# A change to a kernel

A Trainium2 kernel in raw Bass. Each change is traced through the code before it is run; then its result is given, and at the end why.

## The inputs

From the reference program:

~~~python
kernel_name = 'mk_prb_d1_jaxref_r4_a3a1dd'
~~~

The reference program's inputs, by name, type and shape:

~~~text
L0_attn_x: float32 [2, 2048, 256]
L0_attn_Wqk_t: float32 [256, 256]
L0_attn_Wv_t: float32 [256, 256]
L0_attn_Wo_t: float32 [256, 256]
L0_attn_tau_t: float32 [16, 1, 1]
L0_attn_Wqk_c: float32 [256, 256]
L0_attn_Wv_c: float32 [256, 256]
L0_attn_Wo_c: float32 [256, 256]
L0_attn_tau_c: float32 [8, 1, 1]
L0_attn_ln1_w: float32 [256]
L0_attn_ln1_b: float32 [256]
L0_attn_ln2_w: float32 [256]
L0_attn_ln2_b: float32 [256]
L0_attn_gamma1: float32 [256]
L0_attn_gamma2: float32 [256]
L0_ffn_router_W: float32 [256, 8]
L0_ffn_router_b: float32 [8]
L0_ffn_W1: float32 [8, 256, 1024]
L0_ffn_b1: float32 [8, 1024]
L0_ffn_W2: float32 [8, 1024, 256]
L0_ffn_b2: float32 [8, 256]
~~~

## The kernel

This version passes the check below. Parts that the changes do not touch are left out, as marked.

~~~python
from contextlib import ExitStack
import numpy as np
import concourse.bass as bass
from concourse import mybir
F32 = mybir.dt.float32
F32R = mybir.dt.float32r
I32 = mybir.dt.int32
U32 = mybir.dt.uint32
ALU = mybir.AluOpType
ACT = mybir.ActivationFunctionType
AX = mybir.AxisListType
P = 128
EPS = 1e-5
def at_least(eng, sem, value):
    if isinstance(value, int) and value <= 0:
        return
    eng.wait_ge(sem, value)
def apart(eng):
    eng.nop(nofuse=True)
def build(nc, x, Wqk_t, Wv_t, Wo_t, tau_t, Wqk_c, Wv_c, Wo_c, tau_c, ln1_w, ln1_b, ln2_w, ln2_b,
          gamma1, gamma2, router_W, router_b, W1, b1, W2, b2, out):
    NB, S, D = x.shape
    H = tau_t.shape[0]
    CH = tau_c.shape[0]
    DH = D // H
    CD = D // CH
    NE, _, F = W1.shape
    KC = D // P
    FC = F // P
    TOK = NB * S
    TILES = TOK // P
    TB = S // P
    GT = 4
    GROUPS = TILES // GT
    GN = GT * P
    GB = GROUPS // NB
    HC = P // DH
# ... lines 38 to 44 left out
    q_parts = nc.dram_tensor("q_parts", [2, NB * D, S], F32).ap()
    w_parts = nc.dram_tensor("w_parts", [2, NB * H, S], F32).ap()
    x_slots = nc.dram_tensor("x_slots", [SLOT_TILES * P, D], F32).ap()
    y_slots = nc.dram_tensor("y_slots", [SLOT_TILES * P, D], F32).ap()
    xn_rows = nc.dram_tensor("xn_rows", [P, TILES, D], F32).ap()
    b1_cols = nc.dram_tensor("b1_cols", [NE, P, FC], F32).ap()
    with ExitStack() as ctx:
        def sb(name, shape, dt=F32):
            return ctx.enter_context(nc.sbuf_tensor(name, shape, dt))
        def sem(name):
            return ctx.enter_context(nc.semaphore(name))
        ps = ctx.enter_context(nc.psum_tensor("ps", [P, 8, 512], F32))
        XNW = sb("XNW", [P, 3 * 2 * KC * F])
        XN = XNW[:, 0:TILES * D].rearrange("p (t d) -> p t d", t=TILES)
        XN_REST = XNW[:, TILES * D:]
# ... lines 60 to 64 left out
        ident = sb("ident", [P, P])
# ... lines 66 to 69 left out
        wvcT = sb("wvcT", [P, KC, D])
        l1w = sb("l1w", [P, KC])
        l1b = sb("l1b", [P, KC])
# ... lines 73 to 90 left out
        rs_all = sb("rs_all", [P, 2, TILES])
        nmr = sb("nmr", [P, 2, GT])
        bq = sb("bq", [P, KC])
        bv = sb("bv", [P, D])
# ... lines 95 to 100 left out
        def views(area):
            at = [0]
            def take(shape, dt=F32):
                n = int(np.prod(shape))
                words = n if dt == F32 else n // 2
                v = area[:, at[0]:at[0] + words]
                at[0] += words
                assert at[0] <= area.shape[1], at[0]
                if dt != F32:
                    v = v.bitcast(dt)
                if len(shape) > 1:
                    names = "abcdef"[:len(shape)]
                    v = v.rearrange("p (" + " ".join(names) + ") -> p " + " ".join(names),
                                    **{k: s for k, s in zip(names, shape)})
                return v
            return take
        DEEP = 4
        probs = views(shared[:, :])([DEEP, S])
        take = views(shared[:, :])
        xng = take([2, GT, D])
        zg = take([2, GT, D])
        zT = take([2, KC, GN])
# ... lines 123 to 128 stand in the diff
        wvc = take([KC, D])
        take = views(early[:, :])
        xs = take([3, D])
        b2s = take([3, D])
        take = views(work[:, :])
        Vh = take([2, TB, VW])
        lent = take([2 * 2 * GN])
        wp = views(lent)([2, 2, GN])
        take_b = views(lent)
        osb = take_b([2, 512])
        hT = take_b([FC, P])
        rec = take([2, TB])
        scale = take([2])
        big = take([2 * S])
        take_b = views(big)
        qf = take_b([KC, GN])
        sq = take_b([KC, GN])
        qr = take_b([KC, GN])
        wf = take_b([GN])
        wr = take_b([GN])
        spare = take([3 * GN])
        take_b = views(spare)
        lg = take_b([TILES, NE])
# ... lines 152 to 154 left out
        cum = take_b([TILES, NE])
# ... lines 156 to 158 left out
        rw = take([KC, NE])
        rb = take([NE])
        s32 = take([4, TILES])
        s8 = take([6, NE])
        s8i = take([NE]).bitcast(I32)
        io_i = take([SLOT_TILES]).bitcast(I32)
        io_k = take([SLOT_TILES])
        ek = take([SLOT_TILES, NE])
        ek1 = take([SLOT_TILES])
        io_e = take([NE])
        io_ei = take([NE]).bitcast(I32)
        b1row = take([P])
# ... lines 171 to 182 stand in the diff
        w_rest_ready = sem("w_rest_ready")
        w_upper_ready = sem("w_upper_ready")
        rest_ready = sem("rest_ready")
        q2_ready = sem("q2_ready")
        dve_route_step = sem("dve_route_step")
# ... lines 188 to 192 left out
        xn_ready = sem("xn_ready")
        z_ready = sem("z_ready")
        xn_kept = [sem("xn_kept0"), sem("xn_kept1")]
        tr_ready = sem("tr_ready")
        tr_taken = sem("tr_taken")
        router_done = sem("router_done")
        q_ready = sem("q_ready")
        scales_made = sem("scales_made")
        q_taken = sem("q_taken")
        q_split = sem("q_split")
# ... lines 203 to 205 left out
        w_taken = sem("w_taken")
        w_split = sem("w_split")
        q_stored = [sem("q_stored0"), sem("q_stored1")]
        w_stored = [sem("w_stored0"), sem("w_stored1")]
        b1_turned = sem("b1_turned")
        b1_copied = sem("b1_copied")
        b1_stored = sem("b1_stored")
        lg_ready = sem("lg_ready")
# ... lines 214 to 224 left out
        HALF = P // 2
        AUX = 3 * DH
        ROWS = AUX + 4
        SPLIT = float(2 ** 12 + 1)
# ... lines 229 to 231 left out
        def fill_stack(sp, i, hh):
            r0 = i * 2 * DH + hh * DH
            w = w_parts[:, bass.ds(i * 2 + hh, 1), :].rearrange("c h n -> (c h) n")
            for r in range(2):
                at = r * HALF
                for k, part in enumerate((0, 0, 1)):
                    sp.dma_start(stat_raw[at + k * DH:at + (k + 1) * DH, hh], q_parts[part, bass.ds(r0, DH), :]
                                 ).then_inc(stack_loaded[hh], 16)
                for k, part in enumerate((0, 1, 0)):
                    sp.dma_start(mov_raw[at + k * DH:at + (k + 1) * DH, hh].rearrange("d (k n) -> d k n", k=2),
                                 q_parts[part, bass.ds(r0, DH), :].rearrange("d (k r n) -> d r k n", r=2, k=2)[:, r]
                                 ).then_inc(stack_loaded[hh], 16)
# ... lines 244 to 256 stand in the diff
            def _(sp):
                def load_x(G, par):
# ... lines 259 to 290 stand in the diff
                for G in (0, 1):
                    keep(G, G)
                    load_x(G + 2, G)
                    if G == 1:
# ... lines 295 to 324 stand in the diff
                nc.gpsimd.memset(zero, 0.0).then_inc(zero_made, 1)
                nc.gpsimd.memset(ident[:, :], 0.0)
                nc.gpsimd.memset(ones[:, :], 1.0)
                nc.gpsimd.memset(tri, 1.0)
                nc.gpsimd.memset(sel[:, 0:HC], -0.5)
                nc.gpsimd.memset(sel[:, HC:], 0.0)
# ... lines 331 to 334 left out
                nc.gpsimd.affine_select(out=ident[:, :], in_=ident[:, :], compare_op=ALU.not_equal, fill=1.0,
# ... lines 336 to 338 left out
                nc.gpsimd.affine_select(out=sel[:, 0:HC], in_=sel[:, 0:HC], compare_op=ALU.is_ge, fill=0.0,
                                        base=0, pattern=[[-DH, HC]], channel_multiplier=1)
# ... lines 341 to 352 left out
                nc.gpsimd.iota(io_ei, pattern=[[1, NE]], base=0, channel_multiplier=0).then_inc(pool_step, 1)
# ... lines 354 to 371 left out
                pool.wait_ge(v_taken, 2 * GB)
# ... lines 373 to 375 left out
            def _(dve):
                def stats_x(G, par):
# ... lines 378 to 390 left out
                    nc.vector.tensor_scalar(vv[:, par, 0], mv1[:, par, :, 1], EPS, None, ALU.add)
                    nc.vector.tensor_scalar(vv[:, par, 1], mv1[:, par, :, 1], 1.0 + EPS, EPS * EPS,
                                            ALU.mult, ALU.add).then_inc(var1_ready, 1)
                def make_z(G, par):
                    dve.wait_ge(rstd1_ready, G + 1)
                    at_least(dve, xn_ready, G - 1)
                    nc.vector.scalar_tensor_tensor(nmr[:, par], mv1[:, par, :, 0], -1.0,
                                                   rs_all[:, 0, bass.ds(G * GT, GT)], ALU.mult, ALU.mult
                                                   ).then_inc(neg_mean_ready, 1)
                    at_least(dve, tr_ready, 2 * (G - 1))
                    for t in range(GT):
# ... lines 402 to 436 stand in the diff
                nc.vector.tensor_scalar(tau_e[:, :], tau_e[:, :], 2.0 * QK_SCALE, None, ALU.mult).then_inc(scales_made, 1)
                group(1, 1)
                with dve.Fori(1, GROUPS // 2 - 1) as it:
                    for par in range(2):
# ... lines 441 to 459 stand in the diff
                    act.wait_ge(neg_mean_ready, G + 1)
                    at_least(act, xn_kept[par], 32 * (G // 2))
                    for t in range(GT):
                        last = nc.scalar.activation(xng[:, par, t], xg[:, par, t], ACT.Identity,
                                                    bias=nmr[:, par, t:t + 1],
                                                    scale=rs_all[:, 0, bass.ds(G * GT + t, 1)])
                    last.then_inc(xn_ready, 1)
                def take_turned(G, par, k):
                    act.wait_ge(tr_ready, 2 * G + k + 1)
                    if k == 0:
                        at_least(act, v_ready, 2 * (G - 1))
                    nc.scalar.copy(zT[:, par, k], ps[:, k]).then_inc(tr_taken, 1)
                def take_q(G, par):
                    for M in range(KC):
                        act.wait_ge(q_ready, 2 * G + M + 1)
                        if M == 0:
                            at_least(act, q_split, G)
                            at_least(act, w_ready, G)
                        nc.scalar.activation(sq[:, M], ps[:, 3 + M], ACT.Square, bias=bq[:, M:M + 1])
                        nc.scalar.activation(qf[:, M], ps[:, 3 + M], ACT.Identity, bias=bq[:, M:M + 1]
                                             ).then_inc(q_taken, 1)
                def take_v(G, k):
                    b, m0 = G // GB, (G % GB) * GT
                    act.wait_ge(v_ready, 2 * G + k + 1)
                    nc.scalar.copy(A_rows[:, bass.ds(b, 1), bass.ds(m0 + 2 * k, 2)].rearrange("p b m n -> p (b m n)"),
                                   ps[:, 5 + k]).then_inc(v_taken, 1)
                def take_w(G, par):
                    act.wait_ge(w_ready, G + 1)
                    at_least(act, w_split, G)
# ... lines 489 to 494 stand in the diff
                        take_turned(G + 1, 1 - par, 1)
# ... lines 496 to 527 stand in the diff
                    if k == 0:
                        pe.wait_ge(z_ready, G + 1)
                    at_least(pe, tr_taken, 2 * (G - 1) + k + 1)
                    for t in range(GT):
# ... lines 532 to 546 stand in the diff
                    for t in range(GT):
                        for c in range(KC):
                            last = nc.tensor.matmul(ps[:, 2, bass.ds((G * GT + t) * NE, NE)],
                                                    zT[:, par, c, t * P:(t + 1) * P], rw[:, c],
                                                    start=(c == 0), stop=(c == KC - 1))
                    last.then_inc(router_done, 1)
                def product_q(G, par):
                    pe.wait_ge(tr_taken, 2 * G + 2)
                    for M in range(KC):
                        at_least(pe, q_taken, 2 * (G - 1) + M + 1)
                        for c in range(KC):
                            last = nc.tensor.matmul(ps[:, 3 + M], wqk[:, c, M * P:(M + 1) * P], zT[:, par, c],
                                                    start=(c == 0), stop=(c == KC - 1))
                        last.then_inc(q_ready, 1)
                def product_v(G, par, k):
                    at_least(pe, v_taken, 2 * (G - 1) + k + 1)
                    for t in range(2):
                        for c in range(KC):
                            last = nc.tensor.matmul(ps[:, 5 + k, t * D:(t + 1) * D],
                                                    zT[:, par, c, (2 * k + t) * P:(2 * k + t + 1) * P], wv[:, c],
                                                    start=(c == 0), stop=(c == KC - 1))
# ... lines 568 to 580 stand in the diff
                    router(G, par)
                    product_v(G, par, 0)
                    product_v(G, par, 1)
                    product_w(G)
# ... lines 585 to 607 stand in the diff
        b1s = take([3, FC])
        take_s = views(spare)
        xsT = take_s([3, KC, P])
        ysb = take_s([3, D])
        PAIRS = NB * H // 2
# ... lines 613 to 617 left out
        AV, Y, RING = 4, 5, 6
# ... lines 619 to 662 left out
        def bank(i, k):
            first = 0 if isinstance(i, int) and i == 0 else 1
# ... lines 665 to 667 left out
        with nc.Block() as block:
            @block.sync
            def _(sp):
                def load_stack(i, hh):
                    at_least(sp, logits_ready, 2 * (STEPS * (i - 1) + TB * (hh + 1)))
                    fill_stack(sp, i, hh)
                def load_tile(i, tt):
                    n = 3 * (i - FIRST) + tt
                    at_least(sp, y_taken, n - 2)
                    e = sp.value_load(emap[0:1, bass.ds(n, 1)], min_val=0, max_val=NE - 1)
                    def get(dst, src):
                        sp.dma_start(dst, src).then_inc(tile_loaded[tt], 16)
                    get(xs[:, tt], x_slots[bass.ds(n * P, P), :])
                    get(w1s[:, tt], W1[bass.ds(e, 1)].rearrange("e (c p) f -> p (e c) f", p=P))
                    get(b1s[:, tt], b1_cols[bass.ds(e, 1)].rearrange("e p c -> (e p) c"))
                    get(w2s[:, tt], W2[bass.ds(e, 1)].rearrange("e (c p) n -> p (e c) n", p=P))
                    get(b2s[:, tt], b2[bass.ds(e, 1), :].broadcast_to([P, D]))
# ... lines 685 to 690 stand in the diff
                    sp.dma_start(dst[:, :], src.partition_broadcast(P)).then_inc(late_loaded, 16)
                for h in range(CH):
                    c, r = h // 4, h % 4
                    sp.dma_start(tauc[r * CD:(r + 1) * CD, c:c + 1],
                                 tau_c.rearrange("h a b -> h (a b)")[h:h + 1, :].broadcast_to([CD, 1])
                                 ).then_inc(late_loaded, 16)
                for par in range(2):
                    sp.wait_ge(q_stored[par], 2 * 16 * GROUPS // 2)
                    sp.wait_ge(w_stored[par], 2 * 16 * GROUPS // 2)
# ... lines 700 to 703 left out
                sp.wait_ge(b1_stored, 16)
                sp.wait_ge(scattered, 16 * TILES)
# ... lines 706 to 719 left out
                for tt, groups in ((0, (0, 1, 6, 7)), (1, (2, 3)), (2, (4, 5))):
                    sp.wait_ge(y_taken, 3 * (PAIRS - 1 - FIRST) + tt + 1)
                    for G in groups:
                        at = slice(G * GT, (G + 1) * GT)
                        sp.dma_start(XN[:, at], xn_rows[:, at]).then_inc(xn_back, 16)
            @block.gpsimd
            def _(pool):
# ... lines 727 to 730 left out
                def store_y(i, tt):
                    n = 3 * (i - FIRST) + tt
                    pool.wait_ge(y_taken, n + 1)
                    pool.dma_start(y_slots[bass.ds(n * P, P), :], ysb[:, tt]).then_inc(y_stored[tt], 16)
                pool.wait_ge(routed, 1)
                pool.wait_ge(slots_zeroed, 16)
                for par in range(2):
                    pool.wait_ge(xn_kept[par], 32 * GROUPS // 2)
                for t in range(TILES):
                    if t == TILES // 2:
                        copy_v(1, 0)
                    nc.gpsimd.indirect_dma_start(x_slots, bass.IndirectOffsetOnAxis(ap=pos_u[:, t:t + 1], axis=0),
                                                 XN[:, t], None).then_inc(scattered, 16)
# ... lines 744 to 747 left out
                with pool.Fori(FIRST, PAIRS - 1) as i:
# ... lines 749 to 758 left out
            def _(act):
                head_scale = act.alloc_register("head_scale")
                def body(i, route=False):
                    for s in range(STEPS):
                        g = STEPS * i + s
# ... lines 764 to 769 stand in the diff
                            act.wait_ge(logits_ready, 2 * g + half + 1)
                            if half == 0:
                                at_least(act, av_done, g - DEEP + 1)
                            nc.scalar.activation(probs[:, s % DEEP, half * 1024:(half + 1) * 1024],
                                                 ps[:, 2 * half:2 * half + 2].rearrange("p a b -> p (a b)"),
                                                 ACT.Exp, scale=head_scale
                                                 ).then_inc(probs_ready, 1)
                act.wait_ge(scales_made, 1)
                for par in range(2):
                    act.wait_ge(xn_kept[par], 32 * GROUPS // 2)
                body(0, route=True)
                with act.Fori(1, PAIRS) as i:
                    body(i)
            @block.vector
            def _(dve):
# ... lines 785 to 789 left out
                def norm(i, experts, use, hh, shift):
# ... lines 791 to 795 left out
                    nc.vector.reciprocal(r, t4[:, :, :, DH]).then_inc(rec_ready, 1)
# ... lines 797 to 812 left out
                def expert_body(i):
                    rounds = expert_plan()
                    use = use_numbers(rounds)
                    for n in range(ROUNDS):
# ... lines 817 to 820 left out
                        for u in rounds[n]:
# ... lines 822 to 830 left out
                            else:
# ... lines 832 to 835 left out
                                else:
                                    nc.vector.tensor_scalar(hT[:, b], ps[:, bank(i, k), 0:P], b1s[:, a, b:b + 1], 0.0,
                                                            ALU.add, ALU.max).then_inc(ring_taken, 1)
# ... lines 839 to 841 left out
                    ins.then_inc(dve_route_step, 1)
                    dve.wait_ge(dve_route_step, n[0])
                def over_experts(v):
                    return v.unsqueeze(2).broadcast_to([P, TILES, NE])
# ... lines 846 to 854 stand in the diff
                mark(nc.vector.tensor_tensor(ex, ex, over_experts(sm), ALU.mult))
                mark(nc.vector.tensor_reduce(gate[:, :], ex, AX.X, ALU.max))
                mark(nc.vector.tensor_tensor(lg, ex, over_experts(gate[:, :]), ALU.is_equal))
                dve.wait_ge(consts_made, 1)
                dve.wait_ge(iota_rows, 1)
                mark(nc.vector.tensor_scalar(s8[:, 0], io_e, float(NE), None, ALU.add))
                mark(nc.vector.scalar_tensor_tensor(lg, lg, -float(NE), over_tiles(s8[:, 0]), ALU.mult, ALU.add))
                mark(nc.vector.tensor_reduce(idx, lg, AX.X, ALU.min))
                nc.vector.tensor_tensor(mask, over_tiles(io_e), over_experts(idx), ALU.is_equal).then_inc(mask_ready, 1)
                dve.wait_ge(ranks_ready, 1)
                mark(nc.vector.tensor_copy(cnt, ps[:, Y, TILES * NE:2 * TILES * NE].rearrange("p (t e) -> p t e", e=NE)))
                for e in range(NE):
                    last = nc.vector.tensor_tensor_scan(cum[:, :, e], ones[:, 0:TILES], cnt[:, :, e], 0.0,
                                                        ALU.mult, ALU.add)
# ... lines 869 to 902 left out
            def _(pe):
                def logits(i, s):
# ... lines 905 to 908 left out
                    for half in range(2):
                        at_least(pe, probs_ready, 2 * g + half - 1)
                        for r in range(2):
                            rows = slice(r * HALF, r * HALF + ROWS)
# ... lines 913 to 928 left out
                def turn_o(i, k, hh, shift):
                    pe.wait_ge(o_copied, 2 * (i + shift) + hh + 1)
                    for c in range(4):
                        last = nc.tensor.transpose(ps[:, bank(i, k), c * P:(c + 1) * P],
                                                   osb[:, hh, c * P:(c + 1) * P], ident[:, :])
                    last.then_inc(ring_ready, 1)
                def plain_body(i, route=False):
                    uses = plain_plan(i)
                    use = use_numbers(uses)
                    for s in range(STEPS):
                        if s + 1 < STEPS:
# ... lines 940 to 946 stand in the diff
                            nc.tensor.matmul(ps[:, Y, n:2 * n], ones[:, :], picks, start=True, stop=True
                                             ).then_inc(ranks_ready, 1)
                        for u in uses[s]:
                            at_least(pe, ring_taken, ring_base(i, False) + use[u] - 1)
                            turn_o(i, use[u], u[1], u[2])
                        values(i, s)
                def expert(i, u, use):
                    kind, a, b = u
                    if kind == "y":
                        pe.wait_ge(ring_taken, ring_base(i, True) + use[("h", a, b)] + 1)
                        if b == 0:
                            at_least(pe, y_taken, 3 * (i - FIRST) + a)
                        ins = nc.tensor.matmul(ps[:, Y, 0:D], hT[:, b], w2s[:, a, b],
                                               start=(b == 0), stop=(b == FC - 1))
                        if b == FC - 1:
# ... lines 962 to 967 left out
                    elif kind == "x":
                        if b == 0:
                            pe.wait_ge(tile_loaded[a], 16 * TILE_DMAS * (i - FIRST + 1))
                        nc.tensor.transpose(ps[:, bank(i, k), 0:P], xs[:, a, b * P:(b + 1) * P],
                                            ident[:, :]).then_inc(ring_ready, 1)
# ... lines 973 to 1005 left out
        take = views(late[:, :])
# ... lines 1007 to 1060 left out
        with nc.Block() as block:
            @block.sync
            def _(sp):
                def load(G, par):
                    sp.wait_ge(x_added, G - 1)
                    sp.dma_start(xg[:, par], xt[:, bass.ds(G * GT, GT), :]).then_inc(x_again[par], 16)
                def store(G):
                    sp.wait_ge(fin_taken, 2 * G + 2)
                    sp.dma_start(outt[:, bass.ds(G * GT, GT), :], XN[:, bass.ds(G * GT, GT)]).then_inc(out_stored, 16)
# ... lines 1070 to 1076 left out
            def _(pool):
# ... lines 1078 to 1080 left out
                def add_x(G, par):
# ... lines 1082 to 1084 left out
                    nc.gpsimd.tensor_tensor(xv, xv, xg[:, par], ALU.add).then_inc(x_added, 1)
# ... lines 1086 to 1096 left out
            def _(act):
                def take_at(G, par):
                    for c in range(KC):
# ... lines 1100 to 1102 left out
                        nc.scalar.copy(AT[:, par, c], ps[:, c]).then_inc(ring3_taken, 1)
                def take_a2(G, par):
                    for c in range(KC):
                        act.wait_ge(ring3_ready, use_a2(G) + c + 1)
                        nc.scalar.copy(a2T[:, c, bass.ds(G * GN, GN)], ps[:, c]).then_inc(ring3_taken, 1)
# ... lines 1108 to 1110 left out
                def take_gram(b):
                    act.wait_ge(gram_done, GB * (b + 1))
                    bank = ps[:, 4 + b].rearrange("p (c n) -> p c n", c=KC)
                    nc.scalar.copy(gram[:, b], bank).then_inc(gram_copied, 1)
                    act.wait_ge(corner_turned, b + 1)
                    nc.scalar.copy(gram[:, b, 1, 0:P], bank[:, 1, 0:P]).then_inc(gram_copied, 1)
                def take_t(b):
                    act.wait_ge(t_ready, b + 1)
                    nc.scalar.copy(t1[:, b].rearrange("p c n -> p (c n)"), ps[:, T_BANK[b]]).then_inc(t_copied, 1)
# ... lines 1120 to 1122 left out
                def take_r(b):
                    act.wait_ge(r_ready, b + 1)
                    nc.scalar.copy(rr[:, b].rearrange("p c n -> p (c n)"), ps[:, R_BANK[b]]).then_inc(r_copied, 1)
                def stage_f(G, par):
                    at_least(act, fin_ready, 2 * (G - 1))
                    nc.scalar.copy(a2s[:, par], a2T[:, :, bass.ds(G * GN, GN)]).then_inc(staged, 1)
# ... lines 1129 to 1153 left out
            def _(dve):
                nc.vector.memset(ps[:, 4:6], 0.0).then_inc(gram_cleared, 1)
                rows = [P, GT, D]
# ... lines 1157 to 1166 left out
                def make_x1(G, par):
                    for k in range(2):
                        dve.wait_ge(wo_ready, 2 * G + k + 1)
                        xv = XN[:, bass.ds(G * GT + 2 * k, 2)]
                        nc.vector.tensor_tensor(xv, ps[:, 2 + k].rearrange("p (t d) -> p t d", t=2), xv,
                                                ALU.add).then_inc(x1_ready, 1)
# ... lines 1173 to 1181 left out
                    nc.vector.tensor_scalar(ve1[:, par], mv1[:, par, :, 1], EPS, None, ALU.add).then_inc(var3_ready, 1)
# ... lines 1183 to 1203 left out
                def own_dots(b):
# ... lines 1205 to 1210 left out
                    nc.vector.tensor_tensor(dm[:, b], dd[:, b], diag[:, :].unsqueeze(1).broadcast_to([P, KC, CD]),
                                            ALU.mult).then_inc(own_ready, 1)
                    dve.wait_ge(own_ready, b + 1)
                    mark(nc.vector.tensor_reduce(c4[:, b, 0], dm[:, b], AX.X, ALU.add))
                def shifted_logits(b):
# ... lines 1216 to 1223 left out
                    nc.vector.tensor_tensor(l, l, wide(c4[:, b, 1]), ALU.subtract).then_inc(alg_shifted, 1)
# ... lines 1225 to 1239 left out
                def final(G, par):
                    add_expert(G, par)
                    for k in range(2):
                        dve.wait_ge(fin_ready, 2 * G + k + 1)
                        xv = XN[:, bass.ds(G * GT + 2 * k, 2)]
                        nc.vector.tensor_tensor(xv, ps[:, FIN[par] + k].rearrange("p (t d) -> p t d", t=2), xv,
                                                ALU.add).then_inc(fin_taken, 1)
# ... lines 1247 to 1262 left out
                dve.wait_ge(gathered, 16 * TILES)
# ... lines 1264 to 1275 left out
            def _(pe):
# ... lines 1277 to 1312 left out
                def corner(b):
                    pe.wait_ge(gram_copied, 2 * b + 1)
                    nc.tensor.transpose(ps[:, 4 + b, D:D + P], gram[:, b, 0, P:D], ident[:, :]).then_inc(corner_turned, 1)
# ... lines 1316 to 1425 left out
~~~

## The check

Each version is built for the chip and then run in the instruction-level simulator with its race detector on. The run must end, and the outputs must be finite and agree with the reference within bounds. A version can fail by a data race, a semaphore race, a deadlock, NaN or inf, wrong values, a read of memory that it has not written, or a refusal by the build. The simulator fills memory that was never written with NaN and refuses most reads of bytes that still belong to an earlier tile.

## Change 1, to the kernel above

~~~diff
--- before.py
+++ after.py
@@ -123,6 +123,9 @@
         l1bw = take([KC, P])
         rinv = take([TILES])
         qp = views(XN_REST)([2, 2, KC, GN])
+        take = views(XN_REST[:, 2 * KC * GN:])
+        wqk_raw = take([KC, D])
+        wv_raw = take([KC, D])
         take = views(early[:, :])
         wqk = take([KC, D])
         wv = take([KC, D])
@@ -171,12 +174,14 @@
         b1T = take([NE * FC])
         xload = [sem("x_loaded0"), sem("x_loaded1")]
         const_loaded = sem("const_loaded")
+        weights_loaded = sem("weights_loaded")
         late_loaded = sem("late_loaded")
         turned_loaded = sem("turned_loaded")
         pool_step = sem("pool_step")
         stats1_step = sem("stats1_step")
         shift_spread = sem("shift_spread")
         shifts_ready = sem("shifts_ready")
+        shifts_taken = sem("shifts_taken")
         weights_scaled = sem("weights_scaled")
         neg_mean_ready = sem("neg_mean_ready")
         rinv_step = sem("rinv_step")
@@ -244,13 +249,51 @@
                 sp.dma_start(stat_raw[at + AUX + 2:at + AUX + 4, hh], w).then_inc(stack_loaded[hh], 16)
                 sp.dma_start(mov_raw[at + AUX:at + AUX + 2, hh].rearrange("d (k n) -> d k n", k=2),
                              w.rearrange("d (k r n) -> d r k n", r=2, k=2)[:, r]).then_inc(stack_loaded[hh], 16)
+        def keep(G, par):
+            nc.sync.wait_ge(xn_ready, G + 1)
+            nc.sync.dma_start(XN[:, bass.ds(G * GT, GT), :], xng[:, par]).then_inc(xn_kept[par], 16)
+            nc.sync.dma_start(xn_rows[:, bass.ds(G * GT, GT), :], xng[:, par]).then_inc(xn_kept[par], 16)
+        def store_q(G, par):
+            b, tok = G // GB, (G % GB) * GN
+            nc.sync.wait_ge(q_split, G + 1)
+            for part in range(2):
+                nc.sync.dma_start(q_parts[part, bass.ds(b * D, D), bass.ds(tok, GN)]
+                     .rearrange("(c p) n -> p c n", p=P), qp[:, par, part]).then_inc(q_stored[par], 16)
+        def store_w(G, par):
+            b, tok = G // GB, (G % GB) * GN
+            nc.sync.wait_ge(w_split, G + 1)
+            for c in range(KC):
+                nc.sync.dma_start(w_parts[:, bass.ds(b * H + c * HC, HC), bass.ds(tok, GN)].rearrange("c h n -> h c n"),
+                     wp[32 * c:32 * c + HC, par]).then_inc(w_stored[par], 16)
+        def split_q(G, par):
+            nc.vector.wait_ge(q_taken, 2 * G + 2)
+            at_least(nc.vector, q_stored[par], 2 * 16 * (G // 2))
+            nc.vector.scalar_tensor_tensor(qr, qf, SPLIT, qf, ALU.mult, ALU.subtract).then_inc(rest_ready, 1)
+            nc.vector.wait_ge(rest_ready, G + 1)
+            nc.vector.scalar_tensor_tensor(qp[:, par, 0], qf, SPLIT, qr, ALU.mult, ALU.subtract
+                                   ).then_inc(q2_ready, 1)
+            nc.vector.wait_ge(q2_ready, G + 1)
+            nc.vector.tensor_tensor(qp[:, par, 1], qf, qp[:, par, 0], ALU.subtract).then_inc(q_split, 1)
+        def split_w(G, par):
+            rows = slice(0, 64)
+            w = wp[rows, par]
+            nc.vector.wait_ge(w_taken, G + 1)
+            at_least(nc.vector, w_stored[par], 2 * 16 * (G // 2))
+            nc.vector.scalar_tensor_tensor(wr[rows], wf[rows], SPLIT, wf[rows], ALU.mult, ALU.subtract
+                                   ).then_inc(w_rest_ready, 1)
+            nc.vector.wait_ge(w_rest_ready, G + 1)
+            nc.vector.scalar_tensor_tensor(w[:, 0], wf[rows], SPLIT, wr[rows], ALU.mult, ALU.subtract
+                                   ).then_inc(w_upper_ready, 1)
+            nc.vector.wait_ge(w_upper_ready, G + 1)
+            nc.vector.tensor_tensor(w[:, 1], wf[rows], w[:, 0], ALU.subtract).then_inc(w_split, 1)
         def fill_v(i, hh):
             head = 2 * i + hh
             nc.gpsimd.tensor_tensor(Vh[:, hh, :, 0:DH], V[:, bass.ds(head // H, 1), :, bass.ds(head % H, 1)]
                                     .rearrange("p b m h d -> p (b h m) d"),
                                     bv_heads[:, bass.ds(head % H, 1)].broadcast_to([P, TB, DH]), ALU.add
                                     ).then_inc(v_copied, 1)
-        N_CONST = 8 + NB
+        N_CONST = 4 + NB
+        N_WEIGHTS = 4
         N_LATE = 7 + CH
         with nc.Block() as block:
             @block.sync
@@ -259,32 +302,19 @@
                     at_least(sp, xn_ready, G - 1)
                     at_least(sp, z_ready, G - 1)
                     sp.dma_start(xg[:, par], xt[:, bass.ds(G * GT, GT), :]).then_inc(xload[par], 16)
-                def keep(G, par):
-                    sp.wait_ge(xn_ready, G + 1)
-                    sp.dma_start(XN[:, bass.ds(G * GT, GT), :], xng[:, par]).then_inc(xn_kept[par], 16)
-                    sp.dma_start(xn_rows[:, bass.ds(G * GT, GT), :], xng[:, par]).then_inc(xn_kept[par], 16)
-                def store_q(G, par):
-                    b, tok = G // GB, (G % GB) * GN
-                    sp.wait_ge(q_split, G + 1)
-                    for part in range(2):
-                        sp.dma_start(q_parts[part, bass.ds(b * D, D), bass.ds(tok, GN)]
-                                     .rearrange("(c p) n -> p c n", p=P), qp[:, par, part]).then_inc(q_stored[par], 16)
-                def store_w(G, par):
-                    b, tok = G // GB, (G % GB) * GN
-                    sp.wait_ge(w_split, G + 1)
-                    for c in range(KC):
-                        sp.dma_start(w_parts[:, bass.ds(b * H + c * HC, HC), bass.ds(tok, GN)].rearrange("c h n -> h c n"),
-                                     wp[32 * c:32 * c + HC, par]).then_inc(w_stored[par], 16)
                 load_x(0, 0)
                 load_x(1, 1)
+                def weight(dst, src):
+                    sp.dma_start(dst, src).then_inc(weights_loaded, 16)
                 def const(dst, src):
                     sp.dma_start(dst, src).then_inc(const_loaded, 16)
+                weight(wqk_raw, Wqk_t.rearrange("(c p) n -> p c n", p=P))
+                for c in range(KC):
+                    weight(l1w[:, c:c + 1], ln1_w[c * P:(c + 1) * P].rearrange("(p a) -> p a", a=1))
+                weight(wv_raw, Wv_t.rearrange("(c p) n -> p c n", p=P))
+                for c in range(KC):
+                    const(l1b[:, c:c + 1], ln1_b[c * P:(c + 1) * P].rearrange("(p a) -> p a", a=1))
                 const(rw, router_W.rearrange("(c p) e -> p c e", p=P))
-                const(wqk[:, :, :], Wqk_t.rearrange("(c p) n -> p c n", p=P))
-                const(wv[:, :, :], Wv_t.rearrange("(c p) n -> p c n", p=P))
-                for c in range(KC):
-                    const(l1w[:, c:c + 1], ln1_w[c * P:(c + 1) * P].rearrange("(p a) -> p a", a=1))
-                    const(l1b[:, c:c + 1], ln1_b[c * P:(c + 1) * P].rearrange("(p a) -> p a", a=1))
                 const(rb, router_b.partition_broadcast(P))
                 for b in range(NB):
                     const(tau_e[:, b * H:(b + 1) * H], tau_t.rearrange("h a b -> (h a b)").partition_broadcast(P))
@@ -295,30 +325,29 @@
                         store_q(0, 0)
                 sp.dma_start(wvc[:, :, :], Wv_c.rearrange("(c p) n -> p c n", p=P)).then_inc(turned_loaded, 16)
                 sp.dma_start(b1row[0:NE * FC], b1.rearrange("e (c p) -> (e c) p", p=P)).then_inc(turned_loaded, 16)
-                with sp.Fori(1, GROUPS // 2 - 1) as it:
+                def middle(G, par):
+                    keep(G, par)
+                    load_x(G + 2, par)
+                    store_q(G - 1, 1 - par)
+                    store_w(G - 2, par)
+                with sp.Fori(1, GB // 2) as it:
                     for par in range(2):
-                        G = 2 * it + par
-                        keep(G, par)
-                        load_x(G + 2, par)
-                        store_q(G - 1, 1 - par)
-                        store_w(G - 2, par)
-                sp.wait_ge(q_stored[0], 2 * 16 * 3)
-                sp.wait_ge(q_stored[1], 2 * 16 * 2)
+                        middle(2 * it + par, par)
+                middle(GB, 0)
+                keep(GB + 1, 1)
+                load_x(GB + 3, 1)
+                store_w(GB - 1, 1)
+                sp.wait_ge(q_stored[0], 2 * 16 * GB // 2)
+                sp.wait_ge(q_stored[1], 2 * 16 * GB // 2)
                 for par in range(2):
-                    sp.wait_ge(w_stored[par], 2 * 16 * 2)
+                    sp.wait_ge(w_stored[par], 2 * 16 * GB // 2)
                 sp.wait_ge(rows_set, 1)
                 fill_stack(sp, 0, 0)
+                store_q(GB, 0)
                 for G in (GROUPS - 2, GROUPS - 1):
                     keep(G, G % 2)
                     store_q(G - 1, 1 - G % 2)
                     store_w(G - 2, G % 2)
-                fill_stack(sp, 0, 1)
-                store_w(GROUPS - 2, 0)
-                store_q(GROUPS - 1, 1)
-                store_w(GROUPS - 1, 1)
-                sp.wait_ge(b1_copied, 1)
-                sp.dma_start(b1_cols.rearrange("e p c -> p e c"),
-                             b1T.rearrange("p (e c) -> p e c", e=NE)).then_inc(b1_stored, 16)
             @block.gpsimd
             def _(pool):
                 nc.gpsimd.memset(nhalf[:, :, :], -0.5)
@@ -402,35 +431,14 @@
                         last = nc.vector.tensor_scalar(zg[:, par, t], xg[:, par, t], mv1[:, par, t, 0:1],
                                                        rs_all[:, 1, bass.ds(G * GT + t, 1)], ALU.subtract, ALU.mult)
                     last.then_inc(z_ready, 1)
-                def back(G, par):
-                    dve.wait_ge(q_taken, 2 * G + 2)
-                    at_least(dve, q_stored[par], 2 * 16 * (G // 2))
-                    nc.vector.scalar_tensor_tensor(qr, qf, SPLIT, qf, ALU.mult, ALU.subtract).then_inc(rest_ready, 1)
-                    dve.wait_ge(rest_ready, G + 1)
-                    nc.vector.scalar_tensor_tensor(qp[:, par, 0], qf, SPLIT, qr, ALU.mult, ALU.subtract
-                                                   ).then_inc(q2_ready, 1)
-                    dve.wait_ge(q2_ready, G + 1)
-                    nc.vector.tensor_tensor(qp[:, par, 1], qf, qp[:, par, 0], ALU.subtract).then_inc(q_split, 1)
-                def back_w(G, par):
-                    rows = slice(0, 64)
-                    w = wp[rows, par]
-                    dve.wait_ge(w_taken, G + 1)
-                    at_least(dve, w_stored[par], 2 * 16 * (G // 2))
-                    nc.vector.scalar_tensor_tensor(wr[rows], wf[rows], SPLIT, wf[rows], ALU.mult, ALU.subtract
-                                                   ).then_inc(w_rest_ready, 1)
-                    dve.wait_ge(w_rest_ready, G + 1)
-                    nc.vector.scalar_tensor_tensor(w[:, 0], wf[rows], SPLIT, wr[rows], ALU.mult, ALU.subtract
-                                                   ).then_inc(w_upper_ready, 1)
-                    dve.wait_ge(w_upper_ready, G + 1)
-                    nc.vector.tensor_tensor(w[:, 1], wf[rows], w[:, 0], ALU.subtract).then_inc(w_split, 1)
                 def group(G, par, first=False, last=False):
                     make_z(G, par)
                     if not last:
                         stats_x(G + 1, 1 - par)
                     if not first:
-                        back(G - 1, 1 - par)
+                        split_q(G - 1, 1 - par)
                     if not isinstance(G, int) or G >= 2:
-                        back_w(G - 2, par)
+                        split_w(G - 2, par)
                 stats_x(0, 0)
                 group(0, 0, first=True)
                 dve.wait_ge(const_loaded, 16 * N_CONST)
@@ -441,19 +449,6 @@
                         group(2 * it + par, par)
                 group(GROUPS - 2, 0)
                 group(GROUPS - 1, 1, last=True)
-                back_w(GROUPS - 2, 0)
-                nc.vector.reciprocal(rinv, rs_all[:, 1]).then_inc(rinv_step, 1)
-                dve.wait_ge(rinv_step, 1)
-                nc.vector.tensor_tensor(rinv, rinv, rs_all[:, 0], ALU.mult).then_inc(rinv_step, 1)
-                dve.wait_ge(rinv_step, 2)
-                dve.wait_ge(router_done, GROUPS)
-                nc.vector.tensor_tensor(lg, ps[:, 2, 0:TILES * NE].rearrange("p (t e) -> p t e", e=NE),
-                                        rinv.unsqueeze(2).broadcast_to([P, TILES, NE]), ALU.mult).then_inc(rinv_step, 1)
-                dve.wait_ge(rinv_step, 3)
-                nc.vector.tensor_tensor(lg, lg, rb.unsqueeze(1).broadcast_to([P, TILES, NE]), ALU.add
-                                        ).then_inc(lg_ready, 1)
-                back(GROUPS - 1, 1)
-                back_w(GROUPS - 1, 1)
             @block.scalar
             def _(act):
                 def make_xn(G, par):
@@ -489,6 +484,8 @@
                     nc.scalar.copy(wf[0:64], ps[0:64, 7]).then_inc(w_taken, 1)
                 def group(G, par, last=False):
                     take_q(G, par)
+                    finish(G, par, last)
+                def finish(G, par, last=False):
                     if not last:
                         make_xn(G + 1, 1 - par)
                         take_turned(G + 1, 1 - par, 0)
@@ -496,32 +493,32 @@
                     take_v(G, 0)
                     take_v(G, 1)
                     take_w(G, par)
+                act.wait_ge(weights_loaded, 16 * N_WEIGHTS)
+                for c in range(KC):
+                    nc.scalar.activation(wqk[:, c], wqk_raw[:, c], ACT.Identity, scale=l1w[:, c:c + 1])
+                    last = nc.scalar.activation(wv[:, c], wv_raw[:, c], ACT.Identity, scale=l1w[:, c:c + 1])
+                last.then_inc(weights_scaled, 1)
                 act.wait_ge(consts_made, 1)
                 act.wait_ge(const_loaded, 16 * N_CONST)
                 for c in range(KC):
                     last = nc.scalar.activation(l1bw[:, c], ones[:, :], ACT.Identity, scale=l1b[:, c:c + 1])
                 last.then_inc(shift_spread, 1)
-                make_xn(0, 0)
                 for k in range(KC):
                     take_turned(0, 0, k)
                 act.wait_ge(shifts_ready, 1)
-                for c in range(KC):
-                    nc.scalar.activation(wqk[:, c], wqk[:, c], ACT.Identity, scale=l1w[:, c:c + 1])
-                    last = nc.scalar.activation(wv[:, c], wv[:, c], ACT.Identity, scale=l1w[:, c:c + 1])
-                last.then_inc(weights_scaled, 1)
-                nc.scalar.copy(bq[:, :], ps[:, 7, 0:KC])
-                nc.scalar.copy(bv[:, :], ps[:, 7, D:2 * D]).then_inc(weights_scaled, 1)
-                act.wait_ge(weights_scaled, 2)
-                group(0, 0)
+                nc.scalar.copy(bq[:, :], ps[:, 7, 0:KC]).then_inc(shifts_taken, 1)
+                make_xn(0, 0)
+                act.wait_ge(shifts_taken, 1)
+                take_q(0, 0)
+                act.wait_ge(shifts_ready, 2)
+                nc.scalar.copy(bv[:, :], ps[:, 7, D:2 * D]).then_inc(shifts_taken, 1)
+                finish(0, 0)
                 group(1, 1)
                 with act.Fori(1, GROUPS // 2 - 1) as it:
                     for par in range(2):
                         group(2 * it + par, par)
                 group(GROUPS - 2, 0)
                 group(GROUPS - 1, 1, last=True)
-                act.wait_ge(b1_turned, 1)
-                nc.scalar.copy(b1T, ps[:, 0, 0:NE * FC]).then_inc(b1_copied, 1)
-                nc.scalar.copy(wvcT[:, :, :], ps[:, 1].rearrange("p (a b) -> p a b", a=KC))
             @block.tensor
             def _(pe):
                 def turn(G, par, k):
@@ -532,15 +529,19 @@
                         last = nc.tensor.transpose(ps[:, k, t * P:(t + 1) * P],
                                                    zg[:, par, t, k * P:(k + 1) * P], ident[:, :])
                     last.then_inc(tr_ready, 1)
-                def shifts():
+                def shift_q():
+                    pe.wait_ge(weights_loaded, 16 * N_WEIGHTS)
                     pe.wait_ge(const_loaded, 16 * N_CONST)
-                    pe.wait_ge(shift_spread, 1)
                     for M in range(KC):
                         for c in range(KC):
-                            nc.tensor.matmul(ps[:, 7, M:M + 1], wqk[:, c, M * P:(M + 1) * P], l1b[:, c:c + 1],
-                                             start=(c == 0), stop=(c == KC - 1))
+                            last = nc.tensor.matmul(ps[:, 7, M:M + 1], wqk_raw[:, c, M * P:(M + 1) * P], l1b[:, c:c + 1],
+                                                    start=(c == 0), stop=(c == KC - 1))
+                    last.then_inc(shifts_ready, 1)
+                def shift_v():
+                    pe.wait_ge(shift_spread, 1)
+                    pe.wait_ge(shifts_taken, 1)
                     for c in range(KC):
-                        last = nc.tensor.matmul(ps[:, 7, D:2 * D], l1bw[:, c], wv[:, c],
+                        last = nc.tensor.matmul(ps[:, 7, D:2 * D], l1bw[:, c], wv_raw[:, c],
                                                 start=(c == 0), stop=(c == KC - 1))
                     last.then_inc(shifts_ready, 1)
                 def router(G, par):
@@ -568,13 +569,16 @@
                     last.then_inc(v_ready, 1)
                 def product_w(G):
                     pe.wait_ge(q_taken, 2 * G + 2)
+                    pe.wait_ge(shifts_taken, 2)
                     at_least(pe, w_taken, G)
                     for c in range(KC):
                         last = nc.tensor.matmul(ps[32 * c:32 * (c + 1), 7], sel, sq[:, c], start=True, stop=True,
                                                 tile_position=(0, 32 * c))
                     last.then_inc(w_ready, 1)
-                def group(G, par, last=False):
+                def group(G, par, first=False, last=False):
                     product_q(G, par)
+                    if first:
+                        shift_v()
                     if not last:
                         turn(G + 1, 1 - par, 0)
                         turn(G + 1, 1 - par, 1)
@@ -585,23 +589,15 @@
                 pe.wait_ge(consts_made, 1)
                 for k in range(KC):
                     turn(0, 0, k)
-                shifts()
-                pe.wait_ge(weights_scaled, 2)
-                group(0, 0)
+                shift_q()
+                pe.wait_ge(weights_scaled, 1)
+                group(0, 0, first=True)
                 group(1, 1)
                 with pe.Fori(1, GROUPS // 2 - 1) as it:
                     for par in range(2):
                         group(2 * it + par, par)
                 group(GROUPS - 2, 0)
                 group(GROUPS - 1, 1, last=True)
-                pe.wait_ge(turned_loaded, 16 * 2)
-                pe.wait_ge(tr_taken, 2 * GROUPS)
-                nc.tensor.transpose(ps[:, 0, 0:NE * FC], b1row[0:NE * FC], ident[0:NE * FC, 0:NE * FC])
-                for d in range(KC):
-                    for k in range(KC):
-                        last = nc.tensor.transpose(ps[:, 1, (d * KC + k) * P:(d * KC + k + 1) * P],
-                                                   wvc[:, k, d * P:(d + 1) * P], ident[:, :])
-                last.then_inc(b1_turned, 1)
         take_w = views(XNW[:, :])
         w1s = take_w([3, KC, F])
         w2s = take_w([3, FC, D])
@@ -685,6 +681,13 @@
                 sp.wait_ge(zero_made, 1)
                 sp.dma_start(x_slots.rearrange("(k p) d -> p k d", p=P),
                              zero.unsqueeze(1).broadcast_to([P, SLOT_TILES, D])).then_inc(slots_zeroed, 16)
+                fill_stack(sp, 0, 1)
+                store_w(GROUPS - 2, 0)
+                store_q(GROUPS - 1, 1)
+                store_w(GROUPS - 1, 1)
+                sp.wait_ge(b1_copied, 1)
+                sp.dma_start(b1_cols.rearrange("e p c -> p e c"),
+                             b1T.rearrange("p (e c) -> p e c", e=NE)).then_inc(b1_stored, 16)
                 for dst, src in ((wo, Wo_t), (wqkc, Wqk_c), (woc, Wo_c)):
                     sp.dma_start(dst[:, :, :], src.rearrange("(c p) n -> p c n", p=P)).then_inc(late_loaded, 16)
                 for dst, src in ((l2w, ln2_w), (l2b, ln2_b), (g1r, gamma1), (g2r, gamma2)):
@@ -764,6 +767,10 @@
                         if route and s == 2:
                             act.wait_ge(logits_shifted, 1)
                             nc.scalar.activation(ex, lg, ACT.Exp).then_inc(logits_exp, 1)
+                        if route and s == 3:
+                            act.wait_ge(b1_turned, 1)
+                            nc.scalar.copy(wvcT[:, :, :], ps[:, RING + 1].rearrange("p (a b) -> p a b", a=KC))
+                            nc.scalar.copy(b1T, ps[:, RING, 0:NE * FC]).then_inc(b1_copied, 1)
                         if s % TB == 0:
                             act.reg_load(head_scale, tau_bits[0:1, bass.ds(2 * i + s // TB, 1)])
                         for half in range(2):
@@ -846,9 +853,22 @@
                 def over_tiles(v):
                     return v.unsqueeze(1).broadcast_to([P, TILES, NE])
                 mx, sm, pm, idx = (s32[:, k] for k in range(4))
+                nc.vector.reciprocal(rinv, rs_all[:, 1]).then_inc(rinv_step, 1)
+                dve.wait_ge(rinv_step, 1)
+                nc.vector.tensor_tensor(rinv, rinv, rs_all[:, 0], ALU.mult).then_inc(rinv_step, 1)
+                dve.wait_ge(rinv_step, 2)
+                dve.wait_ge(router_done, GROUPS)
+                nc.vector.tensor_tensor(lg, ps[:, 2, 0:TILES * NE].rearrange("p (t e) -> p t e", e=NE),
+                                        rinv.unsqueeze(2).broadcast_to([P, TILES, NE]), ALU.mult).then_inc(rinv_step, 1)
+                dve.wait_ge(rinv_step, 3)
+                nc.vector.tensor_tensor(lg, lg, rb.unsqueeze(1).broadcast_to([P, TILES, NE]), ALU.add
+                                        ).then_inc(lg_ready, 1)
                 dve.wait_ge(lg_ready, 1)
                 mark(nc.vector.tensor_reduce(mx, lg, AX.X, ALU.max))
                 nc.vector.tensor_tensor(lg, lg, over_experts(mx), ALU.subtract).then_inc(logits_shifted, 1)
+                split_q(GROUPS - 1, 1)
+                split_w(GROUPS - 2, 0)
+                split_w(GROUPS - 1, 1)
                 dve.wait_ge(logits_exp, 1)
                 mark(nc.vector.tensor_reduce(sm, ex, AX.X, ALU.add))
                 mark(nc.vector.reciprocal(sm, sm))
@@ -940,7 +960,16 @@
                             logits(i, s + 1)
                         else:
                             logits(i + 1, 0)
+                        if route and s == 1:
+                            pe.wait_ge(turned_loaded, 16 * 2)
+                            nc.tensor.transpose(ps[:, RING, 0:NE * FC], b1row[0:NE * FC], ident[0:NE * FC, 0:NE * FC])
+                            for d in range(KC):
+                                for k in range(KC):
+                                    last = nc.tensor.transpose(ps[:, RING + 1, (d * KC + k) * P:(d * KC + k + 1) * P],
+                                                               wvc[:, k, d * P:(d + 1) * P], ident[:, :])
+                            last.then_inc(b1_turned, 1)
                         if route and s == 10:
+                            pe.wait_ge(b1_copied, 1)
                             pe.wait_ge(mask_ready, 1)
                             picks, n = mask.rearrange("p t e -> p (t e)"), TILES * NE
                             nc.tensor.matmul(ps[:, Y, 0:n], tri, picks, start=True, stop=True)
~~~

### Trace

1. Hunks in diff order.
 - Views: `wqk_raw`, `wv_raw` placed in `XN_REST` from word 2*KC*GN.
 - Semaphores `weights_loaded`, `shifts_taken` added.
 - `keep`, `store_q`, `store_w`, `split_q`, `split_w` hoisted out of the block. `N_CONST` becomes 4+NB, `N_WEIGHTS` 4.
 - Sync, block 1: raw weight loads, a shorter loop plus `middle(GB, 0)`, waits cut to GB groups. `fill_stack(0,1)`, the last stores and the `b1_cols` store leave.
 - Vector, block 1: everything after `group(GROUPS - 1, 1, last=True)` leaves.
 - Scalar, block 1: scaling from raw weights, `bq`/`bv` copies split around `take_q(0, 0)`, `b1T`/`wvcT` copies leave.
 - Tensor, block 1: `shift_q`, `shift_v`, bank 7, a `shifts_taken` wait in `product_w`. Turning of b1 and wvc leaves.
 - Block 2: the removed pieces reappear on sync, scalar (s == 3), vector (before `logits_exp`) and tensor (s == 1, banks RING and RING+1; a wait on `b1_copied` at s == 10).

2. Sizes. `(0, 1, 6, 7)`, `(2, 3)`, `(4, 5)` give GROUPS = 8. With `GB = GROUPS // NB` and the old waits for two groups per parity, GB = 4 and NB = 2, so TILES = 32 and S = 2048. bv stored at `D:2 * D` of a 512-word bank fits D = 256, KC = 2.

3. Do the raw weights collide with `qp`? `qp` has 2048 words per parity, so parity 1 begins at 2048. The raw weights take 2048..3071, inside `qp[:, 1]`. Its first writer is `split_q(1, 1)`, behind `wait_ge(q_taken, 4)`. Scalar reaches that count only after `act.wait_ge(shifts_ready, 2)`, which follows the last raw read by the tensor engine; the scaling reads precede it on scalar too. That reuse is ordered.

4. Load counts. `weights_loaded`: wqk_raw, two l1w, wv_raw = 4. `const_loaded`: two l1b, rw, rb, NB tau = 4+NB. Both equal their constants.

5. Bias start-up. Tensor runs `shift_q` (`shifts_ready` 1); scalar copies bq (`shifts_taken` 1), then `take_q(0, 0)`. Tensor, after `product_q(0)`, passes `shifts_taken` 1 and writes bank 7 columns D:2D (`shifts_ready` 2). Scalar copies bv (`shifts_taken` 2), and `product_w(0)` then overwrites bank 7. No cycle: `product_q(0)` needs only z turned and the weights scaled. bq is a product of unscaled weights with l1b, as before.

6. Sync schedule. `Fori(1, 2)` gives G = 2, 3: stores q1, w0, q2, w1. `middle(4, 0)` gives q3, w2; the next lines give w3. So `q_stored[0]` has q0 and q2 = 4 DMAs = 64, matching 2*16*GB//2; parity 1 has q1 and q3 = 64; `w_stored` is 64 each. No later store is in flight at those waits. `split_q(6, 0)` needs `q_stored[0]` at 96, which comes from `store_q(GB, 0)` after the first stack fill; that fill waits for nothing later than `split_w(3)` among the printed increments. `rows_set` is set in lines left out.

7. Removed vector tail. The old tail started with `back_w(GROUPS - 2, 0)`. Who waited for its increment? `take_w(G, par)` on scalar has `at_least(act, w_split, G)` before `nc.scalar.copy(wf[0:64], ps[0:64, 7])`, to keep `wf` until the previous split is done. The lines are unchanged.
 - First trip: G = 0 waits for nothing; G = 1 needs `w_split` 1 from `split_w(0)` in vector's `group(2)`.
 - Middle: G = 4 needs 4, from `split_w(3)` in vector's `group(5)`.
 - Last: G = 7 needs 7, from `split_w(6, 0)`.
 Vector in block 1 calls `split_w(G - 2, par)` for G = 2..7, that is splits 0..5. `w_split` ends block 1 at 6. The seventh increment now exists only in block 2, after `split_q(GROUPS - 1, 1)`.

8. Can vector enter block 2 while scalar is still in block 1? This turns on whether a block's end joins the engines. The passing code shows that it must. Old scalar ended block 1 with `nc.scalar.copy(wvcT[:, :, :], ps[:, 1]...)`, carrying no increment. In block 2 the tensor engine's first logits overwrite banks 0 and 1: scalar reads `ps[:, 2 * half:2 * half + 2]`, and `at_least(pe, probs_ready, 2 * g + half - 1)` is empty for g = 0, half = 0. No semaphore follows that copy before the overwrite, since the first `probs_ready` comes from reading those logits. The Trainium skill's PSUM page says that two engines on one bank and quadrant collide with an error, so only a join at the block end can have kept the passing version clean. The move of vector and sync tails to the head of the next block is also useful only with such a join.

9. With the join, scalar stands in `take_w(7, 1)` at `w_split >= 7` with the value 6. Vector has finished block 1 and is held at the join that scalar never reaches. Nothing else increments `w_split`. The other waits of `group(7)` are met: `q_split` 7 from `split_q(6, 0)` in vector's `group(7)`, `w_ready` 8 from `product_w(7)`, whose `w_taken` 7 comes from `take_w(6)`, itself needing `w_split` 6, which exists.

10. Remaining places. Sync in block 1 ends with `store_q(6, 0)` and `store_w(5, 1)`, both with producers in block 1. Vector now reads router logits from bank 2 in block 2, while logits for half 1 write banks 2 and 3; a wait on `lg_ready` may sit in lines left out, so this stays open. `wvc` (words 1024..1535 of `early`) overlaps `b2s` (768..1535), but `sp.wait_ge(b1_stored, 16)` follows the transposes through `b1_copied`. The wvcT copy precedes the b1T copy that increments `b1_copied`, which the s == 10 wait covers.

11. Weighing. The start-up chain and the raw-weight reuse close. The open bank 2 question lies in block 2, which would not be reached. The stall at the end of block 1 is fixed by counts, 6 against 7, on every schedule; the one inference is the join at the block end, which the unsignalled `wvcT` copy supports. The forecast is a deadlock, with scalar waiting in `take_w(7, 1)` and the others at the end of block 1.

Verdict before the run: it deadlocks (chance of passing: 8 in 100).

### Result

The version deadlocked.

~~~text
DeadlockException: Deadlock detected!
simulate(): machine quiescent with 6 timeline(s) still parked — deadlock:
  Core 0: PL waits for ACT, ACT waits for DVE, DVE waits for PL.
  The program has branches, so an instruction said to be still to come may never run.
  Core 0: PL is stuck at I-1259 (EventSemaphore, just after kernel.py:291): barrier_Pool_Activation_PE_DVE_SP_gather (Sem96) is 3 and must be >= 4. ACT I-1250 (Drain, just after kernel.py:484) would add 1, but comes 2 instructions after I-876, where ACT is stuck; 8 more instructions would add to it.
  Core 0: ACT is stuck at I-876 (TensorCopy, kernel.py:484): w_split (Sem139) is 6 and must be >= 7. DVE I-2603 (TensorTensor, kernel.py:288) would add 1, but comes 17 instructions after I-1255, where DVE is stuck; 1 more instruction would add to it.
  Core 0: DVE is stuck at I-1255 (EventSemaphore, just before kernel.py:792): barrier_Pool_Activation_PE_DVE_SP_release (Sem97) is 0 and must be >= 1. PL I-1260 (EventSemaphore) would add 4, but comes 1 instruction after I-1259, where PL is stuck; 2 more instructions would add to it.
  Core 0: SP is stuck at I-1257 (EventSemaphore, just before kernel.py:682): barrier_Pool_Activation_PE_DVE_SP_release (Sem97) is 0 and must be >= 1. PL I-1260 (EventSemaphore) would add 4, but comes 1 instruction after I-1259, where PL is stuck; 2 more instructions would add to it.
  ... the rest is left out
~~~

## Trying a fix

Steps 7 and 9 found it: ACT is stuck with `w_split` 6, needing 7; DVE is held at the block-end barrier. Restoring split 6 to block 1 supplies it. Step 10's bank 2 overwrite likely lacks ordering too, so the first half-1 logits wait for `lg_ready`.

~~~diff
--- before.py
+++ after.py
@@ -450,4 +450,5 @@
                 group(GROUPS - 2, 0)
                 group(GROUPS - 1, 1, last=True)
+                split_w(GROUPS - 2, 0)
             @block.scalar
             def _(act):
@@ -868,5 +869,4 @@
                 nc.vector.tensor_tensor(lg, lg, over_experts(mx), ALU.subtract).then_inc(logits_shifted, 1)
                 split_q(GROUPS - 1, 1)
-                split_w(GROUPS - 2, 0)
                 split_w(GROUPS - 1, 1)
                 dve.wait_ge(logits_exp, 1)
@@ -929,4 +929,6 @@
                     for half in range(2):
                         at_least(pe, probs_ready, 2 * g + half - 1)
+                        if isinstance(i, int) and i == 0 and s == 0 and half == 1:
+                            pe.wait_ge(lg_ready, 1)
                         for r in range(2):
                             rows = slice(r * HALF, r * HALF + ROWS)
~~~

Split 6 needs `w_taken` 7 from `take_w(6, 0)` and `w_stored[0]` 96 from stores 0, 2 and 4, all in block 1, so `w_split` reaches 7 before the join. The `lg_ready` wait needs only vector work that does not wait for logits. The remaining risk is block 2: `osb` shares bytes with `wp`, whose last stores now start later, and the ordering of its writer is left out. A pass is likelier than not. Chance of passing: 66 in 100.

The patched version passed the check.

The pass confirms that split 6 in block 1 meets the scalar engine's last wait and that the new `lg_ready` wait brings no deadlock; the version was not run on a chip. The first hunk pair cures the fault by putting split 6 back at the end of block 1; the other moves of the change stay. The `lg_ready` wait rests on left-out lines of `logits`. No run tested it alone, so it may be needed or be added order.

## Why change 1 failed

The end of a block joins the engines, so an increment in block 2 cannot satisfy a wait in block 1. The message shows this by naming the barrier. Before the change, `back_w(GROUPS - 2, 0)` in the vector tail of block 1 supplied the seventh increment. `split_w(GROUPS - 1, 1)` may stay in block 2, since no block 1 wait asks for 8.

A chip would hang too: the barrier and the scalar engine's wait are both semaphore waits in the program, and the missing count does not depend on timing.

The trace in hindsight. The forecast was right. Steps 7 and 9 decided it and hold.

Step 2 speaks loosely of old waits for two groups per parity: the old `q_stored[0]` wait, `2 * 16 * 3`, was for three, though GB = 4 stands. Step 8 inferred the join from the absence of a semaphore, while lines of `logits` are left out, so that inference was partly a guess; the message settles it. Step 6 left `rows_set` to unseen lines.

Step 10's doubt, the `lg` read of bank 2 in block 2 beside the first logits, was not reached in the failing run. The patched version orders the first half-1 logits after that read through `lg_ready`, so its pass does not tell whether the lines left out already did so.

To carry over. When work moves from the end of one `nc.Block()` into the next, list every semaphore it increments and check that no engine still waits for that count in the earlier block. Run the last trip by number, because only the final group may need the moved increment.
